# A change to a kernel

A Trainium2 kernel in raw Bass. Each change is traced through the code before it is run; then its result is given, and at the end why.

## The kernel

This version passes the check below.

~~~python
import concourse.bass as bass
from concourse import mybir
from contextlib import ExitStack
B = 512
D = 128
TABLES = 26
FEATURES = TABLES + 1
TILES = B // 128
LAST = TILES - 1
GROUPS = 32
BANK_GROUPS = GROUPS // 2
ROWS = COLS = FEATURES - 1
KTILES = 4
FIRST = FEATURES - 4 * KTILES
TURNS = [(range(FIRST + 4 * j, FIRST + 4 * j + 4), FIRST + 3 + 4 * j, j, 0) for j in range(4)] + [
    (range(7, 11), 10, 0, 14),
    (range(3, 7), 6, 1, 18),
    (range(1, 3), 2, 2, 22)]
SECOND_TURN = {j: n for n, (_, _, j, row) in enumerate(TURNS) if row}
BIAS_QUADRANT, BIAS_ROW = 3, 31
N1, N2 = 512, 256
K2 = N1 // 128
LOOKED_UP = [3, 4, 5, 7, 8, 10, 20, 24, 25]
LOOKED = len(LOOKED_UP)
VOCAB = 1000
VP = 125
VP_MAIN = VP // 16 * 16
VK = VOCAB // VP
FIRST_CHUNKS = 2
RING = 3
HOT_RING = 14
CHUNKS = KTILES + 1 + 2
CHUNK_RING = 2 * RING
SLOT_TABLE = [None] + LOOKED_UP + [f for f in range(TABLES) if f not in LOOKED_UP]
def dve_tiles(i):
    return VK - 1 - i % 2
def act_tiles_before(i):
    return i * VK - sum(dve_tiles(j) for j in range(i))
BANKS = [range(g, min(g + 4, FEATURES)) for g in range(LOOKED + 1, FEATURES, 4)]
def tower(nc, bottom, ids, hot_ids, tables, w1, w2, b2, w3, out):
    fp32, fp32r, i32 = mybir.dt.float32, mybir.dt.float32r, mybir.dt.int32
    ALU, ACT = mybir.AluOpType, mybir.ActivationFunctionType
    ctx = ExitStack()
    with ctx:
        def sb(name, shape, dt=fp32):
            return ctx.enter_context(nc.sbuf_tensor(name, shape, dt))
        def pb(name, shape):
            return ctx.enter_context(nc.psum_tensor(name, shape, fp32))
        def sem(name):
            return ctx.enter_context(nc.semaphore(name))
        idx = sb("idx", [128, TILES * TABLES], i32)
        hot = sb("hot", [128, RING, B], i32)
        row0 = sb("row0", [VP, 1], i32)
        row0f = sb("row0f", [VP, 1])
        minus_k = sb("minus_k", [VP, 2])
        tab = sb("tab", [128, RING, VK, D])
        tab_hi = sb("tab_hi", [VP, 2, VK, D], fp32r)
        tab_lo = sb("tab_lo", [VP, 2, VK, D], fp32r)
        square = sb("square", [VP, B])
        onehot = sb("onehot", [VP, HOT_RING, B], fp32r)
        bot = sb("bot", [128, TILES, D])
        emb = sb("emb", [128, 2, TABLES - LOOKED, D])
        embT_flat = sb("embT", [128, TILES * 128 * FEATURES + 8])
        embT = embT_flat[:, 0:TILES * 128 * FEATURES].rearrange("d (t p f) -> d t p f", p=128, f=FEATURES)
        bot_hi = sb("bot_hi", [128, TILES, 128], fp32r)
        bot_lo = sb("bot_lo", [128, TILES, 128], fp32r)
        sel = sb("sel", [128, len(TURNS), 4, 32])
        rows = sb("rows", [128, 2, COLS, GROUPS])
        prod_hi = sb("prod_hi", [128, KTILES, 128], fp32r)
        prod_lo = sb("prod_lo", [128, KTILES, 128], fp32r)
        w_hi = sb("w_hi", [128, CHUNKS, N1], fp32r)
        w_lo = sb("w_lo", [128, CHUNKS, N1], fp32r)
        b2s = sb("b2s", [1, N2])
        w3s = sb("w3s", [128, N2])
        b2_hi = sb("b2_hi", [1, N2], fp32r)
        b2_lo = sb("b2_lo", [1, N2], fp32r)
        ones = sb("ones", [128, 128])
        ones_r = sb("ones_r", [1, 128], fp32r)
        ident = sb("ident", [128, 128])
        h1 = sb("h1", [128, N1])
        h1T_hi = sb("h1T_hi", [128, K2, 128], fp32r)
        h1T_lo = sb("h1T_lo", [128, K2, 128], fp32r)
        h2w = sb("h2w", [128, N2])
        y = sb("y", [128, TILES])
        pT = [pb(f"pT{i}", [128, 512]) for i in range(2)]
        pG = [pb(f"pG{i}", [128, 2, 512]) for i in range(2)]
        pH1 = pb("pH1", [128, N1])
        pH2 = pb("pH2", [128, N2])
        s_ids = sem("s_ids")
        s_hotids = [sem(f"s_hotids{i}") for i in range(LOOKED)]
        s_tab = [sem(f"s_tab{i}") for i in range(LOOKED)]
        s_tab0_rest = sem("s_tab0_rest")
        s_bot = sem("s_bot")
        s_w = [sem(f"s_w{c}") for c in range(CHUNKS)]
        s_small = sem("s_small")
        s_b2 = sem("s_b2")
        s_ident0 = sem("s_ident0")
        s_ident = sem("s_ident")
        s_row0 = sem("s_row0")
        s_row0f = sem("s_row0f")
        s_rel = sem("s_rel")
        s_ones = sem("s_ones")
        s_pad = sem("s_pad")
        s_sel0 = sem("s_sel0")
        s_sel = sem("s_sel")
        s_prod1 = sem("s_prod1")
        s_row = [[sem(f"s_row{t}_{k}") for k in range(len(BANKS))] for t in range(TILES)]
        s_tabhi = sem("s_tabhi")
        s_tablo = sem("s_tablo")
        s_hotv = sem("s_hotv")
        s_sq = sem("s_sq")
        s_hota = sem("s_hota")
        s_look = sem("s_look")
        s_lookc = sem("s_lookc")
        s_bank = sem("s_bank")
        s_bankv = sem("s_bankv")
        s_banka = sem("s_banka")
        s_bothi = sem("s_bothi")
        s_botlo = sem("s_botlo")
        s_whi = sem("s_whi")
        s_wlo = sem("s_wlo")
        s_gram = sem("s_gram")
        s_rowsa = sem("s_rowsa")
        s_rowsv = sem("s_rowsv")
        s_turn = sem("s_turn")
        s_phi = sem("s_phi")
        s_plo = sem("s_plo")
        s_l1 = sem("s_l1")
        s_h1 = sem("s_h1")
        s_h1p = sem("s_h1p")
        s_h1hi = sem("s_h1hi")
        s_h1lo = sem("s_h1lo")
        s_l2 = sem("s_l2")
        s_y = sem("s_y")
        s_out = sem("s_out")
        block = ctx.enter_context(nc.Block())
        w1_hi, w1_lo = w_hi[:, 0:KTILES + 1, :], w_lo[:, 0:KTILES + 1, :]
        w2_hi, w2_lo = (w[:, KTILES + 1:, :].rearrange("p c (k n) -> p (c k) n", n=N2) for w in (w_hi, w_lo))
        def bank_slots(t, i):
            slots = BANKS[i]
            return embT[:, t, :, slots[0]:slots[-1] + 1].rearrange("d p f -> d f p")
        def bank(t, i):
            return pT[(t * len(BANKS) + i) % 2][:, 0:128 * len(BANKS[i])].rearrange(
                "d (f p) -> d f p", p=128)
        def hot_rows(i, k):
            return onehot[:, (i * VK + k) % HOT_RING, :]
        def wait_hot_free(engine, i, k):
            if i * VK + k >= HOT_RING:
                engine.wait_ge(s_look, i * VK + k - HOT_RING + 1)
        def chunk(c):
            table = (LOOKED + (c % CHUNK_RING) // 2) % RING
            return tab[:, table, VK // 2 * (c % 2):VK // 2 * (c % 2 + 1), :].rearrange("p k d -> p (k d)")
        def even(t, i):
            return (t * len(BANKS) + i) % 2 == 0
        def gram_blocks(t):
            return pG[t % 2][:, :, 0:BANK_GROUPS * COLS].rearrange("p b (i c) -> p b i c", c=COLS)
        def h1_turned(t, half):
            return pG[t % 2][:, half, 0:256].rearrange("p (k b) -> p k b", b=128)
        def products(t):
            return pG[t % 2][:, 0, :].rearrange("r (k p) -> r k p", p=128)
        def copy_rows(copy, t, half):
            return copy(rows[:, t % 2, :, BANK_GROUPS * half:BANK_GROUPS * (half + 1)],
                        gram_blocks(t)[:, half, :, :].rearrange("r i c -> r c i"))
        def h1_parts(t):
            if t < LAST:
                return [(pH1[:, :], slice(0, N1))]
            return [(pH1[:, 0:N1 // 2], slice(0, N1 // 2)), (pT[1][:, 0:N1 // 2], slice(N1 // 2, N1))]
        @block.sync
        def _(sp):
            def load_table(i, p0, p1, k0, k1, loaded):
                sp.dma_start(tab[p0:p1, i % RING, k0:k1, :], tables[LOOKED_UP[i]].rearrange(
                    "(p k) d -> p k d", k=VK)[p0:p1, k0:k1, :]).then_inc(loaded, 16)
            def load_lookup(i):
                if i >= RING:
                    sp.wait_ge(s_look, (i - RING + 1) * VK)
                sp.dma_start(hot[:, i % RING, :], hot_ids[i:i + 1, :].broadcast_to([128, B])).then_inc(s_hotids[i], 16)
                load_table(i, 0, VP_MAIN, 0, VK, s_tab[i])
                load_table(i, VP_MAIN, VP, 0, VK, s_tab[i])
            def load_weights(c):
                if c < CHUNK_RING:
                    sp.wait_ge(s_look, (LOOKED - RING + c // 2 + 1) * VK)
                else:
                    sp.wait_ge(s_wlo, c - CHUNK_RING + 1)
                if c <= KTILES:
                    dst, src = chunk(c), w1[:, c, :]
                else:
                    dst = chunk(c).rearrange("p (k n) -> p k n", n=N2)
                    src = w2.rearrange("(k p) n -> p k n", p=128)[:, 2 * (c - KTILES - 1):2 * (c - KTILES), :]
                sp.dma_start(dst, src).then_inc(s_w[c], 16)
            sp.dma_start(idx[:, :], ids.rearrange("(p t) f -> p (t f)", t=TILES)).then_inc(s_ids, 16)
            sp.wait_ge(s_ids, 16)
            load_table(0, 0, VP_MAIN, 0, VK // 2, s_tab[0])
            load_table(0, VP_MAIN, VP, 0, VK, s_tab[0])
            load_table(0, 0, VP_MAIN, VK // 2, VK, s_tab0_rest)
            sp.dma_start(bot[:, :, :], bottom.rearrange("(p t) d -> p t d", t=TILES)).then_inc(s_bot, 16)
            load_lookup(1)
            load_lookup(2)
            sp.dma_start(b2s[:, :], b2.unsqueeze(0)).then_inc(s_small, 16)
            sp.dma_start(w3s[:, :], w3.rearrange("n o -> o n").broadcast_to([128, N2])).then_inc(s_small, 16)
            for i in range(RING, LOOKED):
                load_lookup(i)
            for c in range(CHUNKS):
                load_weights(c)
            sp.wait_ge(s_y, TILES)
            sp.dma_start(out.rearrange("(p t) o -> p (t o)", t=TILES), y[:, :]).then_inc(s_out, 16)
            sp.wait_ge(s_out, 16)
        @block.gpsimd
        def _(pool):
            nc.gpsimd.iota(row0[:, :], [[0, 1]], base=0, channel_multiplier=VK).then_inc(s_row0, 1)
            nc.gpsimd.memset(ident[:, :], 0.0).then_inc(s_ident0, 1)
            pool.wait_ge(s_ident0, 1)
            nc.gpsimd.affine_select(out=ident[:, :], in_=ident[:, :], compare_op=ALU.not_equal, fill=1.0,
                                    base=0, pattern=[[-1, 128]], channel_multiplier=1).then_inc(s_ident, 1)
            pool.wait_ge(s_ids, 16)
            for t in range(TILES):
                for i, slots in enumerate(BANKS):
                    if t >= 2:
                        pool.wait_ge(s_bank, 1 + (t - 2) * len(BANKS) + i + 1)
                    for g in slots:
                        f = SLOT_TABLE[g]
                        c = t * TABLES + f
                        nc.gpsimd.indirect_dma_start(
                            out=emb[:, t % 2, g - LOOKED - 1, :], out_offset=None, in_=tables[f],
                            in_offset=bass.IndirectOffsetOnAxis(ap=idx[:, c:c + 1], axis=0),
                        ).then_inc(s_row[t][i], 16)
        @block.vector
        def _(dve):
            def copy_bank(t, i):
                if even(t, i):
                    dve.wait_ge(s_bank, 1 + t * len(BANKS) + i + 1)
                    nc.vector.tensor_copy(bank_slots(t, i), bank(t, i)).then_inc(s_bankv, 1)
            def subtract(lo, whole, hi):
                return nc.vector.tensor_tensor(lo, whole, hi, ALU.subtract)
            def low_products(t, part=None):
                ks = slice(0, KTILES) if part is None else slice(2 * part, 2 * part + 2)
                if t > 0:
                    dve.wait_ge(s_l1, t)
                else:
                    dve.wait_ge(s_prod1, 2)
                dve.wait_ge(s_phi, t + 1 if part is None else t + 2)
                subtract(prod_lo[0:127, ks, :], products(t)[0:127, ks, :], prod_hi[0:127, ks, :]).then_inc(s_plo, 1)
            def second_rows(t):
                dve.wait_ge(s_gram, 2 * t + 2)
                if t >= 2:
                    dve.wait_ge(s_turn, t - 1)
                copy_rows(nc.vector.tensor_copy, t, 1).then_inc(s_rowsv, 1)
            def low_weights(c0, c1):
                for c in range(c0, c1):
                    dve.wait_ge(s_whi, c + 1)
                    subtract(w_lo[:, c, :], chunk(c), w_hi[:, c, :]).then_inc(s_wlo, 1)
            def low_h1(t):
                for half in range(2):
                    dve.wait_ge(s_h1hi, 2 * t + half + 1)
                    if t > 0:
                        dve.wait_ge(s_l2, t)
                    subtract(h1T_lo[:, 2 * half:2 * half + 2, :], h1_turned(t, half),
                             h1T_hi[:, 2 * half:2 * half + 2, :]).then_inc(s_h1lo, 1)
            def layer3(t):
                dve.wait_ge(s_l2, t + 1)
                if t > 0:
                    dve.wait_ge(s_y, t)
                nc.vector.scalar_tensor_tensor(out=h2w[:, :], in0=pH2[:, :], scalar=0.0, in1=w3s[:, :],
                                               op0=ALU.max, op1=ALU.mult, accum_out=y[:, t:t + 1]).then_inc(s_y, 1)
            for m in range(2):
                nc.vector.memset(minus_k[:, m:m + 1], -float(VK - 2 + m))
            nc.vector.memset(ones[:, :], 1.0).then_inc(s_ones, 1)
            nc.vector.memset(embT_flat[:, TILES * 128 * FEATURES:], 0.0).then_inc(s_pad, 1)
            nc.vector.memset(prod_lo[:, :, :].bitcast(fp32), 0.0).then_inc(s_prod1, 1)
            nc.vector.memset(sel[:, :, :, :], 0.0).then_inc(s_sel0, 1)
            dve.wait_ge(s_row0, 1)
            nc.vector.tensor_copy(row0f[:, :], row0[:, :]).then_inc(s_row0f, 1)
            dve.wait_ge(s_sel0, 1)
            dve.wait_ge(s_ident, 1)
            for n, (_, features, j, row) in enumerate(TURNS):
                nc.vector.tensor_copy(sel[:, n, :, row:row + features], ident[:, :].rearrange(
                    "r (s f) -> r s f", f=32)[:, :, 0:features]).then_inc(s_sel, 1)
            dve.wait_ge(s_row0f, 1)
            for i in range(LOOKED):
                dve.wait_ge(s_hotids[i], 16)
                nc.vector.tensor_scalar(hot[0:VP, i % RING, :], hot[0:VP, i % RING, :], row0f[:, :], None,
                                        ALU.subtract).then_inc(s_rel, 1)
                dve.wait_ge(s_rel, i + 1)
                for k in range(dve_tiles(i)):
                    wait_hot_free(dve, i, k)
                    nc.vector.tensor_scalar(hot_rows(i, k), hot[0:VP, i % RING, :], float(k), None,
                                            ALU.is_equal).then_inc(s_hotv, 1)
                dve.wait_ge(s_tabhi, i + 2)
                if i >= 2:
                    dve.wait_ge(s_look, (i - 1) * VK)
                subtract(tab_lo[:, i % 2, :, :], tab[0:VP, i % RING, :, :], tab_hi[:, i % 2, :, :]).then_inc(s_tablo, 1)
                if 2 <= i < 2 + len(BANKS):
                    copy_bank(0, i - 2)
            low_weights(0, FIRST_CHUNKS)
            for i in range(LOOKED - 2, len(BANKS)):
                copy_bank(0, i)
            dve.wait_ge(s_bothi, 1)
            subtract(bot_lo[:, :, :], embT[:, :, :, 0], bot_hi[:, :, :]).then_inc(s_botlo, 1)
            dve.wait_ge(s_small, 32)
            nc.vector.tensor_copy(ones_r[:, :], ones[0:1, :]).then_inc(s_b2, 1)
            nc.vector.tensor_copy(b2_hi[:, :], b2s[:, :]).then_inc(s_b2, 1)
            dve.wait_ge(s_b2, 2)
            subtract(b2_lo[:, :], b2s[:, :], b2_hi[:, :]).then_inc(s_b2, 1)
            copy_bank(1, 0)
            copy_bank(1, 1)
            low_weights(2, 3)
            second_rows(0)
            copy_bank(1, 3)
            low_weights(3, KTILES + 1)
            low_products(0)
            low_weights(KTILES + 1, CHUNKS)
            second_rows(1)
            low_h1(0)
            layer3(0)
            low_products(1)
            copy_bank(2, 0)
            copy_bank(2, 2)
            low_h1(1)
            layer3(1)
            copy_bank(2, 4)
            second_rows(2)
            low_products(2)
            copy_bank(3, 1)
            low_h1(2)
            layer3(2)
            copy_bank(3, 3)
            second_rows(3)
            for part in range(2):
                low_products(3, part)
            low_h1(3)
            layer3(3)
        @block.scalar
        def _(act):
            def copy_bank(t, i):
                if not even(t, i):
                    act.wait_ge(s_bank, 1 + t * len(BANKS) + i + 1)
                    nc.scalar.copy(bank_slots(t, i), bank(t, i)).then_inc(s_banka, 1)
            def start_lookup(i):
                if i >= 2:
                    act.wait_ge(s_look, (i - 1) * VK)
                step = VK // 2 if i == 0 else VK
                for k in range(0, VK, step):
                    if k == 0:
                        act.wait_ge(s_tab[i], 32)
                    else:
                        act.wait_ge(s_tab0_rest, 16)
                    nc.scalar.copy(tab_hi[:, i % 2, k:k + step, :], tab[0:VP, i % RING, k:k + step, :]).then_inc(s_tabhi, 1)
                act.wait_ge(s_rel, i + 1)
                for k in range(dve_tiles(i), VK):
                    n = act_tiles_before(i) + k - dve_tiles(i)
                    if n > 0:
                        act.wait_ge(s_hota, n)
                    nc.scalar.activation(square[:, :], hot[0:VP, i % RING, :], ACT.Square,
                                         bias=minus_k[:, k - VK + 2:k - VK + 3]).then_inc(s_sq, 1)
                    act.wait_ge(s_sq, n + 1)
                    wait_hot_free(act, i, k)
                    nc.scalar.activation(hot_rows(i, k), square[:, :], ACT.Relu,
                                         bias=ones[0:VP, 0:1], scale=-1.0).then_inc(s_hota, 1)
            def high_weights(c0, c1):
                for c in range(c0, c1):
                    act.wait_ge(s_w[c], 16)
                    nc.scalar.copy(w_hi[:, c, :], chunk(c)).then_inc(s_whi, 1)
            def high_products(t, part=None):
                ks = slice(0, KTILES) if part is None else slice(2 * part, 2 * part + 2)
                if t > 0:
                    act.wait_ge(s_l1, t)
                act.wait_ge(s_turn, t + 1)
                nc.scalar.copy(prod_hi[0:127, ks, :], products(t)[0:127, ks, :]).then_inc(s_phi, 1)
            def first_rows(t):
                act.wait_ge(s_gram, 2 * t + 1)
                if t >= 2:
                    act.wait_ge(s_turn, t - 1)
                copy_rows(nc.scalar.copy, t, 0).then_inc(s_rowsa, 1)
            def relu(t, halves=(0, 1)):
                for half in halves:
                    act.wait_ge(s_l1, t + 1 if t < LAST else t + 1 + half)
                    if t > 0:
                        act.wait_ge(s_h1p, 2 * (t - 1) + half + 1)
                    cols = slice(N1 // 2 * half, N1 // 2 * (half + 1))
                    psum = pH1[:, cols] if t < LAST else h1_parts(t)[half][0]
                    nc.scalar.activation(h1[:, cols], psum, ACT.Relu).then_inc(s_h1, 1)
            def high_h1(t, halves=(0, 1)):
                for half in halves:
                    act.wait_ge(s_h1p, 2 * t + half + 1)
                    if t > 0:
                        act.wait_ge(s_l2, t)
                    nc.scalar.copy(h1T_hi[:, 2 * half:2 * half + 2, :], h1_turned(t, half)).then_inc(s_h1hi, 1)
            act.wait_ge(s_ids, 16)
            act.dma_start(hot[:, 0, :], hot_ids[0:1, :].broadcast_to([128, B])).then_inc(s_hotids[0], 16)
            act.wait_ge(s_ones, 1)
            nc.scalar.copy(prod_hi[:, :, :], ones[:, :].unsqueeze(1).broadcast_to([128, KTILES, 128])).then_inc(s_prod1, 1)
            start_lookup(0)
            for i in range(LOOKED):
                if i + 1 < LOOKED:
                    start_lookup(i + 1)
                else:
                    high_weights(0, FIRST_CHUNKS)
                if i == 0:
                    act.wait_ge(s_bank, 1)
                    nc.scalar.copy(embT[:, :, :, 0], pT[1][:, :].rearrange("d (t p) -> d t p", p=128)).then_inc(s_banka, 1)
                act.wait_ge(s_look, (i + 1) * VK)
                nc.scalar.copy(embT[:, :, :, 1 + i], pG[i % 2][:, 0, :].rearrange(
                    "d (t p) -> d t p", p=128)).then_inc(s_lookc, 1)
                if 0 < i <= len(BANKS):
                    copy_bank(0, i - 1)
            act.wait_ge(s_banka, 1)
            nc.scalar.copy(bot_hi[:, :, :], embT[:, :, :, 0]).then_inc(s_bothi, 1)
            copy_bank(1, 0)
            copy_bank(1, 1)
            high_weights(2, 3)
            first_rows(0)
            copy_bank(1, 2)
            high_weights(3, KTILES + 1)
            act.wait_ge(s_prod1, 2)
            high_products(0)
            copy_bank(1, 4)
            high_weights(KTILES + 1, CHUNKS)
            first_rows(1)
            relu(0)
            high_h1(0)
            high_products(1)
            copy_bank(2, 1)
            relu(1)
            copy_bank(2, 3)
            high_h1(1)
            first_rows(2)
            copy_bank(3, 0)
            high_products(2)
            relu(2)
            high_h1(2)
            copy_bank(3, 2)
            copy_bank(3, 4)
            first_rows(3)
            for part in range(2):
                high_products(3, part)
            for half in range(2):
                relu(3, [half])
                high_h1(3, [half])
        @block.tensor
        def _(pe):
            def transpose_bank(t, i):
                slots = BANKS[i]
                pe.wait_ge(s_row[t][i], 16 * len(slots))
                n = (t * len(BANKS) + i) // 2
                if not even(t, i):
                    pe.wait_ge(s_banka, 1 + n)
                elif n > 0:
                    pe.wait_ge(s_bankv, n)
                for m, g in enumerate(slots):
                    last = nc.tensor.transpose(bank(t, i)[:, m, :], emb[:, t % 2, g - LOOKED - 1, :], ident[:, :])
                last.then_inc(s_bank, 1)
            def gram(t, half, quarters=(0, 1)):
                if half == 0 and quarters[0] == 0:
                    copied = (t + 1) * len(BANKS)
                    pe.wait_ge(s_bankv, (copied + 1) // 2)
                    pe.wait_ge(s_banka, 1 + copied // 2)
                for i in range(BANK_GROUPS // 2 * quarters[0], BANK_GROUPS // 2 * (quarters[-1] + 1)):
                    for s in range(4):
                        p = GROUPS * s + half * BANK_GROUPS + i
                        first = (t * 128 + p) * FEATURES
                        last = nc.tensor.matmul(gram_blocks(t)[32 * s:32 * s + 32, half, i, :],
                                                embT_flat[:, first:first + 32], embT[:, t, p, 1:FEATURES],
                                                start=True, stop=True)
                if quarters[-1] == 1:
                    last.then_inc(s_gram, 1)
            def turn(t):
                if t == 0:
                    pe.wait_ge(s_sel, len(TURNS))
                pe.wait_ge(s_rowsa, t + 1)
                pe.wait_ge(s_rowsv, t + 1)
                for s in range(4):
                    for n, (columns, _, j, row) in enumerate(TURNS):
                        c = columns[0] - 1
                        last = nc.tensor.matmul(products(t)[32 * j:32 * j + 32, 0:len(columns), 32 * s:32 * s + 32],
                                                sel[:, n, s, :], rows[:, t % 2, c:c + len(columns), :],
                                                start=row == 0, stop=SECOND_TURN.get(j, n) == n)
                last.then_inc(s_turn, 1)
            def high_terms(psum, a_hi, b_hi, b_lo, start, ready):
                for k in range(b_hi.shape[1]):
                    ready(k)
                    nc.tensor.matmul(psum, a_hi[:, k, :], b_hi[:, k, :], start=start and k == 0, stop=False)
                    nc.tensor.matmul(psum, a_hi[:, k, :], b_lo[:, k, :], start=False, stop=False)
            def low_terms(psum, a_lo, b_hi, stop, ready):
                K = b_hi.shape[1]
                for k in range(K):
                    ready(k)
                    last = nc.tensor.matmul(psum, a_lo[:, k, :], b_hi[:, k, :], start=False, stop=stop and k == K - 1)
                return last
            def layer1_bottom(t):
                if t == 0:
                    pe.wait_ge(s_wlo, KTILES + 1)
                    pe.wait_ge(s_bothi, 1)
                    pe.wait_ge(s_botlo, 1)
                else:
                    pe.wait_ge(s_h1, 2 * t)
                for psum, cols in h1_parts(t):
                    high_terms(psum, bot_hi[:, t:t + 1, :], w1_hi[:, KTILES:, cols], w1_lo[:, KTILES:, cols], True,
                               lambda k: None)
                    low_terms(psum, bot_lo[:, t:t + 1, :], w1_hi[:, KTILES:, cols], False, lambda k: None)
            def parts_to(t, k):
                return t + 1 if t < LAST else t + 1 + k // 2
            def layer1_high(t, part, k0=0, k1=KTILES):
                psum, cols = part
                high_terms(psum, prod_hi[:, k0:k1, :], w1_hi[:, k0:k1, cols], w1_lo[:, k0:k1, cols], False,
                           lambda k: pe.wait_ge(s_phi, parts_to(t, k0 + k)))
            def layer1_low(t, part):
                psum, cols = part
                low_terms(psum, prod_lo, w1_hi[:, 0:KTILES, cols], True,
                          lambda k: pe.wait_ge(s_plo, parts_to(t, k))).then_inc(s_l1, 1)
            def layer1_products(t):
                for part in h1_parts(t):
                    layer1_high(t, part)
                    layer1_low(t, part)
            def transpose_h1(t, halves=(0, 1)):
                for half in halves:
                    pe.wait_ge(s_h1, 2 * t + half + 1)
                    for n in range(2):
                        col = 128 * (2 * half + n)
                        last = nc.tensor.transpose(h1_turned(t, half)[:, n, :], h1[:, col:col + 128], ident[:, :])
                    last.then_inc(s_h1p, 1)
            def layer2_high(t, half):
                if half == 0:
                    if t == 0:
                        pe.wait_ge(s_wlo, CHUNKS)
                        pe.wait_ge(s_b2, 3)
                    else:
                        pe.wait_ge(s_y, t)
                    nc.tensor.matmul(pH2[:, :], ones_r[:, :], b2_hi[:, :], start=True, stop=False)
                    nc.tensor.matmul(pH2[:, :], ones_r[:, :], b2_lo[:, :], start=False, stop=False)
                tiles = slice(2 * half, 2 * half + 2)
                high_terms(pH2[:, :], h1T_hi[:, tiles, :], w2_hi[:, tiles, :], w2_lo[:, tiles, :], False,
                           lambda k: pe.wait_ge(s_h1hi, 2 * t + half + 1))
            def layer2_low(t, half):
                tiles = slice(2 * half, 2 * half + 2)
                last = low_terms(pH2[:, :], h1T_lo[:, tiles, :], w2_hi[:, tiles, :], half == 1,
                                 lambda k: pe.wait_ge(s_h1lo, 2 * t + half + 1))
                if half == 1:
                    last.then_inc(s_l2, 1)
            def layer2(t):
                for half in range(2):
                    layer2_high(t, half)
                for half in range(2):
                    layer2_low(t, half)
            for i in range(LOOKED):
                if i >= 2:
                    pe.wait_ge(s_lookc, i - 1)
                for k in range(VK):
                    pe.wait_ge(s_tabhi, i + 1 if i == 0 and k < VK // 2 else i + 2)
                    if k < dve_tiles(i):
                        pe.wait_ge(s_hotv, i * VK - act_tiles_before(i) + k + 1)
                    else:
                        pe.wait_ge(s_hota, act_tiles_before(i) + k - dve_tiles(i) + 1)
                    nc.tensor.matmul(pG[i % 2][:, 0, :], tab_hi[:, i % 2, k, :], hot_rows(i, k),
                                     start=(k == 0), stop=False)
                pe.wait_ge(s_tablo, i + 1)
                for k in range(VK):
                    nc.tensor.matmul(pG[i % 2][:, 0, :], tab_lo[:, i % 2, k, :], hot_rows(i, k),
                                     start=False, stop=(k == VK - 1)).then_inc(s_look, 1)
                if i == 0:
                    pe.wait_ge(s_ident, 1)
                    pe.wait_ge(s_bot, 16)
                    for t in range(TILES):
                        last = nc.tensor.transpose(pT[1][:, 128 * t:128 * (t + 1)], bot[:, t, :], ident[:, :])
                    last.then_inc(s_bank, 1)
                elif i <= len(BANKS):
                    transpose_bank(0, i - 1)
            transpose_bank(1, 0)
            transpose_bank(1, 1)
            pe.wait_ge(s_lookc, LOOKED)
            pe.wait_ge(s_pad, 1)
            gram(0, 0)
            gram(0, 1)
            transpose_bank(1, 2)
            turn(0)
            transpose_bank(1, 3)
            transpose_bank(1, 4)
            layer1_bottom(0)
            whole, = h1_parts(0)
            gram(1, 0, [0])
            layer1_high(0, whole, 0, 2)
            gram(1, 0, [1])
            layer1_high(0, whole, 2, 4)
            gram(1, 1, [0])
            layer1_low(0, whole)
            gram(1, 1, [1])
            transpose_h1(0)
            turn(1)
            layer2(0)
            transpose_bank(2, 0)
            layer1_bottom(1)
            layer1_products(1)
            transpose_bank(2, 1)
            transpose_bank(2, 2)
            transpose_h1(1)
            transpose_bank(2, 3)
            layer2(1)
            transpose_bank(2, 4)
            gram(2, 0)
            gram(2, 1)
            transpose_bank(3, 0)
            turn(2)
            layer1_bottom(2)
            layer1_products(2)
            transpose_bank(3, 1)
            transpose_h1(2)
            layer2(2)
            transpose_bank(3, 2)
            transpose_bank(3, 3)
            transpose_bank(3, 4)
            gram(3, 0)
            gram(3, 1)
            layer1_bottom(3)
            turn(3)
            first, second = h1_parts(3)
            layer1_high(3, first)
            layer1_low(3, first)
            layer1_high(3, second)
            transpose_h1(3, [0])
            layer1_low(3, second)
            layer2_high(3, 0)
            transpose_h1(3, [1])
            layer2_low(3, 0)
            layer2_high(3, 1)
            layer2_low(3, 1)
def weight_rows():
    import numpy as np
    zero = FEATURES * (FEATURES - 1) // 2 + D + 1
    feature = [0] + [f + 1 for f in SLOT_TABLE[1:]]
    rows = np.full((4, 32, KTILES + 1), zero)
    place = {(f, g): (j, row + f, k) for columns, features, j, row in TURNS
             for k, g in enumerate(columns) for f in range(min(features, g))}
    for (f, g), at in place.items():
        a, b = sorted((feature[f], feature[g]))
        rows[at] = a * (2 * FEATURES - a - 1) // 2 + b - a - 1
    rows[BIAS_QUADRANT, BIAS_ROW, 0] = zero - 1
    rows = rows.reshape(128, KTILES + 1)
    rows[:, KTILES] = zero - 1 - D + np.arange(D)
    return rows
def kernel(**inputs):
    import numpy as np
    import concourse.bacc as bacc
    from concourse import mybir
    from concourse.bass_utils import run_bass_kernel_spmd as run
    nc = bacc.Bacc("TRN2", target_bir_lowering=False, num_devices=1)
    w1 = np.asarray(inputs["W_top1"])
    b1 = np.asarray(inputs["b_top1"])
    ids = np.asarray(inputs["ids"])
    arrays = {"bottom": inputs["r_bottom_output"], "ids": ids}
    arrays["hot_ids"] = ids.reshape(128, TILES, TABLES).transpose(2, 1, 0)[LOOKED_UP].reshape(LOOKED, B)
    arrays.update({f"tbl_{f}": inputs[f"tbl_{f}"] for f in range(TABLES)})
    arrays["w1"] = np.concatenate([w1, b1[None], np.zeros_like(b1[None])])[weight_rows()]
    arrays.update({"w2": inputs["W_top2"], "b2": inputs["b_top2"], "w3": inputs["W_top3"]})
    arrays = {name: np.ascontiguousarray(a) for name, a in arrays.items()}
    aps = {name: nc.dram_tensor(name, a.shape, mybir.dt.from_np(a.dtype), kind="ExternalInput").ap()
           for name, a in arrays.items()}
    out = nc.dram_tensor("out", (B, 1), mybir.dt.float32, kind="ExternalOutput").ap()
    tower(nc, aps["bottom"], aps["ids"], aps["hot_ids"], [aps[f"tbl_{f}"] for f in range(TABLES)],
          aps["w1"], aps["w2"], aps["b2"], aps["w3"], out)
    r = run(nc, [arrays], core_ids=[0])
    return r.results[0]["out"]
~~~

## The check

Each version is built for the chip and then run in the instruction-level simulator with its race detector on. The run must end, and the outputs must be finite and agree with the reference within bounds. A version can fail by a data race, a semaphore race, a deadlock, NaN or inf, wrong values, a read of memory that it has not written, or a refusal by the build. The simulator fills memory that was never written with NaN and refuses most reads of bytes that still belong to an earlier tile. The race detector takes semaphore waits and drains, with what follows from them, as order. Queue order serves between TensorE's matmuls and transposes, except in the row-tile case below; on another engine it does not order a compute instruction's write after an earlier compute instruction's read, whatever the distance. It also counts as data races, when nothing orders them, two engines on one PSUM bank and 32-partition quadrant, reads included; two matmuls from different row tiles of one tiling mode into one bank and quadrant; and two Pool instructions in which different Q7 cores both read or both write the same 16 partitions, the cores being counted from each operand's start partition. A wait on an engine's compute instruction covers its earlier compute instructions. Most reads of SBUF or PSUM bytes last written under another tensor's name are refused, padding included.

## Change 1, to the kernel above

~~~diff
--- before.py
+++ after.py
@@ -20,22 +20,26 @@
 BIAS_QUADRANT, BIAS_ROW = 3, 31
 N1, N2 = 512, 256
 K2 = N1 // 128
-LOOKED_UP = [3, 4, 5, 7, 8, 10, 20, 24, 25]
+LOOKED_UP = [3, 4, 5, 7, 2, 8, 10, 20, 24, 25]
 LOOKED = len(LOOKED_UP)
-VOCAB = 1000
 VP = 125
 VP_MAIN = VP // 16 * 16
-VK = VOCAB // VP
+VKS = [1250 // VP if f == 2 else 1000 // VP for f in LOOKED_UP]
+VK_KINDS = sorted(set(VKS))
+VK_MAX = max(VKS)
+ACT_KS = range(6, VK_MAX)
 FIRST_CHUNKS = 2
 RING = 3
 HOT_RING = 14
 CHUNKS = KTILES + 1 + 2
 CHUNK_RING = 2 * RING
 SLOT_TABLE = [None] + LOOKED_UP + [f for f in range(TABLES) if f not in LOOKED_UP]
+def before(i):
+    return sum(VKS[:i])
 def dve_tiles(i):
-    return VK - 1 - i % 2
+    return VKS[i] - 1 - i % 2 if VKS[i] == 8 else VKS[i] - 2
 def act_tiles_before(i):
-    return i * VK - sum(dve_tiles(j) for j in range(i))
+    return before(i) - sum(dve_tiles(j) for j in range(i))
 BANKS = [range(g, min(g + 4, FEATURES)) for g in range(LOOKED + 1, FEATURES, 4)]
 def tower(nc, bottom, ids, hot_ids, tables, w1, w2, b2, w3, out):
     fp32, fp32r, i32 = mybir.dt.float32, mybir.dt.float32r, mybir.dt.int32
@@ -50,12 +54,12 @@
             return ctx.enter_context(nc.semaphore(name))
         idx = sb("idx", [128, TILES * TABLES], i32)
         hot = sb("hot", [128, RING, B], i32)
-        row0 = sb("row0", [VP, 1], i32)
-        row0f = sb("row0f", [VP, 1])
-        minus_k = sb("minus_k", [VP, 2])
-        tab = sb("tab", [128, RING, VK, D])
-        tab_hi = sb("tab_hi", [VP, 2, VK, D], fp32r)
-        tab_lo = sb("tab_lo", [VP, 2, VK, D], fp32r)
+        row0 = sb("row0", [VP, len(VK_KINDS)], i32)
+        row0f = sb("row0f", [VP, len(VK_KINDS)])
+        minus_k = sb("minus_k", [VP, len(ACT_KS)])
+        tab = sb("tab", [128, RING, VK_MAX, D])
+        tab_hi = sb("tab_hi", [VP, 2, VK_MAX, D], fp32r)
+        tab_lo = sb("tab_lo", [VP, 2, VK_MAX, D], fp32r)
         square = sb("square", [VP, B])
         onehot = sb("onehot", [VP, HOT_RING, B], fp32r)
         bot = sb("bot", [128, TILES, D])
@@ -143,13 +147,13 @@
             return pT[(t * len(BANKS) + i) % 2][:, 0:128 * len(BANKS[i])].rearrange(
                 "d (f p) -> d f p", p=128)
         def hot_rows(i, k):
-            return onehot[:, (i * VK + k) % HOT_RING, :]
+            return onehot[:, (before(i) + k) % HOT_RING, :]
         def wait_hot_free(engine, i, k):
-            if i * VK + k >= HOT_RING:
-                engine.wait_ge(s_look, i * VK + k - HOT_RING + 1)
+            if before(i) + k >= HOT_RING:
+                engine.wait_ge(s_look, before(i) + k - HOT_RING + 1)
         def chunk(c):
             table = (LOOKED + (c % CHUNK_RING) // 2) % RING
-            return tab[:, table, VK // 2 * (c % 2):VK // 2 * (c % 2 + 1), :].rearrange("p k d -> p (k d)")
+            return tab[:, table, 4 * (c % 2):4 * (c % 2 + 1), :].rearrange("p k d -> p (k d)")
         def even(t, i):
             return (t * len(BANKS) + i) % 2 == 0
         def gram_blocks(t):
@@ -169,16 +173,16 @@
         def _(sp):
             def load_table(i, p0, p1, k0, k1, loaded):
                 sp.dma_start(tab[p0:p1, i % RING, k0:k1, :], tables[LOOKED_UP[i]].rearrange(
-                    "(p k) d -> p k d", k=VK)[p0:p1, k0:k1, :]).then_inc(loaded, 16)
+                    "(p k) d -> p k d", k=VKS[i])[p0:p1, k0:k1, :]).then_inc(loaded, 16)
             def load_lookup(i):
                 if i >= RING:
-                    sp.wait_ge(s_look, (i - RING + 1) * VK)
+                    sp.wait_ge(s_look, before(i - RING + 1))
                 sp.dma_start(hot[:, i % RING, :], hot_ids[i:i + 1, :].broadcast_to([128, B])).then_inc(s_hotids[i], 16)
-                load_table(i, 0, VP_MAIN, 0, VK, s_tab[i])
-                load_table(i, VP_MAIN, VP, 0, VK, s_tab[i])
+                load_table(i, 0, VP_MAIN, 0, VKS[i], s_tab[i])
+                load_table(i, VP_MAIN, VP, 0, VKS[i], s_tab[i])
             def load_weights(c):
                 if c < CHUNK_RING:
-                    sp.wait_ge(s_look, (LOOKED - RING + c // 2 + 1) * VK)
+                    sp.wait_ge(s_look, before(LOOKED - RING + c // 2 + 1))
                 else:
                     sp.wait_ge(s_wlo, c - CHUNK_RING + 1)
                 if c <= KTILES:
@@ -189,9 +193,9 @@
                 sp.dma_start(dst, src).then_inc(s_w[c], 16)
             sp.dma_start(idx[:, :], ids.rearrange("(p t) f -> p (t f)", t=TILES)).then_inc(s_ids, 16)
             sp.wait_ge(s_ids, 16)
-            load_table(0, 0, VP_MAIN, 0, VK // 2, s_tab[0])
-            load_table(0, VP_MAIN, VP, 0, VK, s_tab[0])
-            load_table(0, 0, VP_MAIN, VK // 2, VK, s_tab0_rest)
+            load_table(0, 0, VP_MAIN, 0, VKS[0] // 2, s_tab[0])
+            load_table(0, VP_MAIN, VP, 0, VKS[0], s_tab[0])
+            load_table(0, 0, VP_MAIN, VKS[0] // 2, VKS[0], s_tab0_rest)
             sp.dma_start(bot[:, :, :], bottom.rearrange("(p t) d -> p t d", t=TILES)).then_inc(s_bot, 16)
             load_lookup(1)
             load_lookup(2)
@@ -206,7 +210,8 @@
             sp.wait_ge(s_out, 16)
         @block.gpsimd
         def _(pool):
-            nc.gpsimd.iota(row0[:, :], [[0, 1]], base=0, channel_multiplier=VK).then_inc(s_row0, 1)
+            for n, vk in enumerate(VK_KINDS):
+                nc.gpsimd.iota(row0[:, n:n + 1], [[0, 1]], base=0, channel_multiplier=vk).then_inc(s_row0, 1)
             nc.gpsimd.memset(ident[:, :], 0.0).then_inc(s_ident0, 1)
             pool.wait_ge(s_ident0, 1)
             nc.gpsimd.affine_select(out=ident[:, :], in_=ident[:, :], compare_op=ALU.not_equal, fill=1.0,
@@ -261,13 +266,13 @@
                     dve.wait_ge(s_y, t)
                 nc.vector.scalar_tensor_tensor(out=h2w[:, :], in0=pH2[:, :], scalar=0.0, in1=w3s[:, :],
                                                op0=ALU.max, op1=ALU.mult, accum_out=y[:, t:t + 1]).then_inc(s_y, 1)
-            for m in range(2):
-                nc.vector.memset(minus_k[:, m:m + 1], -float(VK - 2 + m))
+            for m, k in enumerate(ACT_KS):
+                nc.vector.memset(minus_k[:, m:m + 1], -float(k))
             nc.vector.memset(ones[:, :], 1.0).then_inc(s_ones, 1)
             nc.vector.memset(embT_flat[:, TILES * 128 * FEATURES:], 0.0).then_inc(s_pad, 1)
             nc.vector.memset(prod_lo[:, :, :].bitcast(fp32), 0.0).then_inc(s_prod1, 1)
             nc.vector.memset(sel[:, :, :, :], 0.0).then_inc(s_sel0, 1)
-            dve.wait_ge(s_row0, 1)
+            dve.wait_ge(s_row0, len(VK_KINDS))
             nc.vector.tensor_copy(row0f[:, :], row0[:, :]).then_inc(s_row0f, 1)
             dve.wait_ge(s_sel0, 1)
             dve.wait_ge(s_ident, 1)
@@ -277,7 +282,8 @@
             dve.wait_ge(s_row0f, 1)
             for i in range(LOOKED):
                 dve.wait_ge(s_hotids[i], 16)
-                nc.vector.tensor_scalar(hot[0:VP, i % RING, :], hot[0:VP, i % RING, :], row0f[:, :], None,
+                nc.vector.tensor_scalar(hot[0:VP, i % RING, :], hot[0:VP, i % RING, :],
+                                        row0f[:, VK_KINDS.index(VKS[i]):VK_KINDS.index(VKS[i]) + 1], None,
                                         ALU.subtract).then_inc(s_rel, 1)
                 dve.wait_ge(s_rel, i + 1)
                 for k in range(dve_tiles(i)):
@@ -286,8 +292,9 @@
                                             ALU.is_equal).then_inc(s_hotv, 1)
                 dve.wait_ge(s_tabhi, i + 2)
                 if i >= 2:
-                    dve.wait_ge(s_look, (i - 1) * VK)
-                subtract(tab_lo[:, i % 2, :, :], tab[0:VP, i % RING, :, :], tab_hi[:, i % 2, :, :]).then_inc(s_tablo, 1)
+                    dve.wait_ge(s_look, before(i - 1))
+                subtract(tab_lo[:, i % 2, 0:VKS[i], :], tab[0:VP, i % RING, 0:VKS[i], :],
+                         tab_hi[:, i % 2, 0:VKS[i], :]).then_inc(s_tablo, 1)
                 if 2 <= i < 2 + len(BANKS):
                     copy_bank(0, i - 2)
             low_weights(0, FIRST_CHUNKS)
@@ -301,10 +308,9 @@
             dve.wait_ge(s_b2, 2)
             subtract(b2_lo[:, :], b2s[:, :], b2_hi[:, :]).then_inc(s_b2, 1)
             copy_bank(1, 0)
-            copy_bank(1, 1)
             low_weights(2, 3)
             second_rows(0)
-            copy_bank(1, 3)
+            copy_bank(1, 2)
             low_weights(3, KTILES + 1)
             low_products(0)
             low_weights(KTILES + 1, CHUNKS)
@@ -316,13 +322,12 @@
             copy_bank(2, 2)
             low_h1(1)
             layer3(1)
-            copy_bank(2, 4)
             second_rows(2)
             low_products(2)
-            copy_bank(3, 1)
+            copy_bank(3, 0)
             low_h1(2)
             layer3(2)
-            copy_bank(3, 3)
+            copy_bank(3, 2)
             second_rows(3)
             for part in range(2):
                 low_products(3, part)
@@ -336,21 +341,21 @@
                     nc.scalar.copy(bank_slots(t, i), bank(t, i)).then_inc(s_banka, 1)
             def start_lookup(i):
                 if i >= 2:
-                    act.wait_ge(s_look, (i - 1) * VK)
-                step = VK // 2 if i == 0 else VK
-                for k in range(0, VK, step):
+                    act.wait_ge(s_look, before(i - 1))
+                step = VKS[0] // 2 if i == 0 else VKS[i]
+                for k in range(0, VKS[i], step):
                     if k == 0:
                         act.wait_ge(s_tab[i], 32)
                     else:
                         act.wait_ge(s_tab0_rest, 16)
                     nc.scalar.copy(tab_hi[:, i % 2, k:k + step, :], tab[0:VP, i % RING, k:k + step, :]).then_inc(s_tabhi, 1)
                 act.wait_ge(s_rel, i + 1)
-                for k in range(dve_tiles(i), VK):
+                for k in range(dve_tiles(i), VKS[i]):
                     n = act_tiles_before(i) + k - dve_tiles(i)
                     if n > 0:
                         act.wait_ge(s_hota, n)
                     nc.scalar.activation(square[:, :], hot[0:VP, i % RING, :], ACT.Square,
-                                         bias=minus_k[:, k - VK + 2:k - VK + 3]).then_inc(s_sq, 1)
+                                         bias=minus_k[:, k - ACT_KS[0]:k - ACT_KS[0] + 1]).then_inc(s_sq, 1)
                     act.wait_ge(s_sq, n + 1)
                     wait_hot_free(act, i, k)
                     nc.scalar.activation(hot_rows(i, k), square[:, :], ACT.Relu,
@@ -397,22 +402,20 @@
                 if i == 0:
                     act.wait_ge(s_bank, 1)
                     nc.scalar.copy(embT[:, :, :, 0], pT[1][:, :].rearrange("d (t p) -> d t p", p=128)).then_inc(s_banka, 1)
-                act.wait_ge(s_look, (i + 1) * VK)
+                act.wait_ge(s_look, before(i + 1))
                 nc.scalar.copy(embT[:, :, :, 1 + i], pG[i % 2][:, 0, :].rearrange(
                     "d (t p) -> d t p", p=128)).then_inc(s_lookc, 1)
                 if 0 < i <= len(BANKS):
                     copy_bank(0, i - 1)
             act.wait_ge(s_banka, 1)
             nc.scalar.copy(bot_hi[:, :, :], embT[:, :, :, 0]).then_inc(s_bothi, 1)
-            copy_bank(1, 0)
             copy_bank(1, 1)
             high_weights(2, 3)
             first_rows(0)
-            copy_bank(1, 2)
             high_weights(3, KTILES + 1)
+            copy_bank(1, 3)
             act.wait_ge(s_prod1, 2)
             high_products(0)
-            copy_bank(1, 4)
             high_weights(KTILES + 1, CHUNKS)
             first_rows(1)
             relu(0)
@@ -420,15 +423,14 @@
             high_products(1)
             copy_bank(2, 1)
             relu(1)
+            high_h1(1)
             copy_bank(2, 3)
-            high_h1(1)
             first_rows(2)
-            copy_bank(3, 0)
             high_products(2)
             relu(2)
+            copy_bank(3, 1)
             high_h1(2)
-            copy_bank(3, 2)
-            copy_bank(3, 4)
+            copy_bank(3, 3)
             first_rows(3)
             for part in range(2):
                 high_products(3, part)
@@ -543,18 +545,18 @@
             for i in range(LOOKED):
                 if i >= 2:
                     pe.wait_ge(s_lookc, i - 1)
-                for k in range(VK):
-                    pe.wait_ge(s_tabhi, i + 1 if i == 0 and k < VK // 2 else i + 2)
+                for k in range(VKS[i]):
+                    pe.wait_ge(s_tabhi, i + 1 if i == 0 and k < VKS[0] // 2 else i + 2)
                     if k < dve_tiles(i):
-                        pe.wait_ge(s_hotv, i * VK - act_tiles_before(i) + k + 1)
+                        pe.wait_ge(s_hotv, before(i) - act_tiles_before(i) + k + 1)
                     else:
                         pe.wait_ge(s_hota, act_tiles_before(i) + k - dve_tiles(i) + 1)
                     nc.tensor.matmul(pG[i % 2][:, 0, :], tab_hi[:, i % 2, k, :], hot_rows(i, k),
                                      start=(k == 0), stop=False)
                 pe.wait_ge(s_tablo, i + 1)
-                for k in range(VK):
+                for k in range(VKS[i]):
                     nc.tensor.matmul(pG[i % 2][:, 0, :], tab_lo[:, i % 2, k, :], hot_rows(i, k),
-                                     start=False, stop=(k == VK - 1)).then_inc(s_look, 1)
+                                     start=False, stop=(k == VKS[i] - 1)).then_inc(s_look, 1)
                 if i == 0:
                     pe.wait_ge(s_ident, 1)
                     pe.wait_ge(s_bot, 16)
@@ -572,7 +574,6 @@
             transpose_bank(1, 2)
             turn(0)
             transpose_bank(1, 3)
-            transpose_bank(1, 4)
             layer1_bottom(0)
             whole, = h1_parts(0)
             gram(1, 0, [0])
@@ -591,9 +592,8 @@
             transpose_bank(2, 1)
             transpose_bank(2, 2)
             transpose_h1(1)
+            layer2(1)
             transpose_bank(2, 3)
-            layer2(1)
-            transpose_bank(2, 4)
             gram(2, 0)
             gram(2, 1)
             transpose_bank(3, 0)
@@ -605,7 +605,6 @@
             layer2(2)
             transpose_bank(3, 2)
             transpose_bank(3, 3)
-            transpose_bank(3, 4)
             gram(3, 0)
             gram(3, 1)
             layer1_bottom(3)
~~~

### Trace

1. The diff in order.
 - Constants: table 2 joins at position 4, so LOOKED becomes 10. VKS is [8,8,8,8,10,8,8,8,8,8]; `before(i)` gives 0,8,16,24,32,42,50,58,66,74,82. BANKS become 11–14, 15–18, 19–22, 23–26: four banks instead of five.
 - SBUF: row0/row0f two columns, minus_k four, tab/tab_hi/tab_lo ten tiles deep, emb 16 slots.
 - hot_rows, wait_hot_free, chunk: re-indexed through `before` or the literal 4.
 - SP loads: s_look thresholds and per-table k.
 - Pool: two iotas, s_row0 to 2.
 - DVE: memsets, scalar column, sliced tab_lo, copy_bank list.
 - ACT: start_lookup thresholds, minus_k index, copy_bank list, order of `high_h1(1)` and `copy_bank(2, 3)`.
 - PE: lookup loop, removed (t,4) transposes, `layer2(1)` ahead of bank (2,3).

2. Space, bytes per partition. idx 416, hot 6144, small columns 32, tab 15360, tab_hi and tab_lo 20480, square 2048, onehot 28672, bot 2048, emb 16384, embT 55328, bot_hi/lo 4096, sel 3584, rows 6656, prod 4096, weights 28672, b2s/w3s/b2 parts 4096, ones/ones_r/ident 1536, h1 group 6144, h2w 1024, y 16. The total is 206832 against about 208 KiB usable (the Trainium skill's SBUF page). It fits with about 6 KiB over.

3. Row bases. Pool writes `row0[:, n:n + 1]` with multipliers 8 and 10. Both operands start at partition 0 and touch different columns, so the same Q7 core serves the same partitions. `dve.wait_ge(s_row0, len(VK_KINDS))` waits for 2, the sum of both increments. row0f is copied whole, and `dve.wait_ge(s_row0f, 1)` precedes its use. Table 2 picks column 1, so the result is id − 10p, and k runs 0..9 over `(p k) d` with k=10: 125·10 = 1250 rows. That the input has exactly 1250 rows is not printed; the constant says so.

4. One-hot split. `dve_tiles` is 7,6,7,6,8,6,7,6,7,6. For table 4 ACT does k=8,9 with `minus_k` columns 2,3, set to −8 and −9. Odd i use 6,7 (columns 0,1); even 8-tile tables use 7 (column 1). Does ACT read minus_k unordered? ACT waits s_ones, incremented by a later DVE memset, and that wait covers the four earlier ones. PE's hotv threshold for i=4, k=0 is 32−6+1 = 27; DVE's tiles before it are 7+6+7+6 = 26. For hota at k=8 it is 6+1 = 7. Both agree.

5. Ring of 14 one-hots. Global index g overwrites g−14, and the wait is s_look ≥ g−13. Low matmuls increment s_look once each in global order, so the wait names the last reader. Can the ten-tile table lock the ring? Lookup 4's last tile, g=41, needs s_look ≥ 28, four low matmuls of lookup 3. Those need tablo 4, made by DVE in trip i=3 before trip 4, and lookup 3's one-hots, made earlier on both engines; PE's lookc ≥ 2 was met before `start_lookup(4)`. Lookup 5's last, g=49, needs 36, inside lookup 4's lows, whose inputs precede. The last lookup, g=81, needs 68, inside lookup 8. No cycle appears.

6. Tab ring. Load i waits `before(i-2)`, all of lookup i−3, whose low matmuls followed the ACT copy and DVE subtraction. tab_hi and tab_lo slot reuse waits `before(i-1)`, all of lookup i−2. Reads stop at VKS[i], so tiles 8 and 9 of a slot never loaded are not read. For i=0 the step is 4, giving tabhi 2; each later table gives one, matching i+2.

7. Weight chunks. chunk 0,1 lie in slot 1, 2,3 in slot 2, 4,5 in slot 0. Waits are before(8)=66, before(9)=74, before(10)=82: lookups 7, 8, 9 in slots 1, 2, 0. Correct slots. Chunk halves are tiles 0–3 and 4–7 on all 128 partitions, contiguous within a depth of 10, and written by the load before being read. Chunk 6 waits wlo ≥ 1, after both readers of chunk 0.

8. Bank parity with four banks: even i goes to pT[0] and DVE, odd i to pT[1] and ACT, on every tile. DVE's list is (0,0),(0,2) in loop trips 2 and 4, then (1,0),(1,2),(2,0),(2,2),(3,0),(3,2). ACT's is (0,1),(0,3) in trips 2 and 4, then (1,1),(1,3),(2,1),(2,3),(3,1),(3,3). Each is there once, in order. `range(LOOKED - 2, len(BANKS))` is range(8,4), empty, and nothing is lost by it. gram(t) needs bankv 2(t+1) and banka 1+2(t+1), exactly those totals. Pool's emb reuse waits s_bank for the same bank two tiles back; each s_row reaches 64.

9. Does the new order deadlock in tile 1? PE's (1,2) needs bankv 3, DVE's (1,0), which waits only on (1,0). DVE then does second_rows(0) before (1,2). turn(0) needs both row copies, and ACT's first_rows(0) precedes (1,3). PE's (1,3) needs banka 4, met by (1,1). ACT copies (1,3) before high_products(0); layer1_bottom(0) needs wlo 5, fed by `high_weights(3, KTILES + 1)`, issued ahead of that copy. gram(1) needs banka 5, so it follows. This closes.

10. Tiles 2 and 3. (2,2) needs bankv 5, DVE's (2,0), after low_products(1), which needs turn(1). transpose_h1(1) needs relu(1), after ACT's (2,1), already transposed. layer2(1) now needs high_h1(1), which ACT issues before (2,3); PE transposes (2,3) after layer2(1), so the reordering on both engines matches. gram(2) needs banka 7, with (2,3) copied before first_rows(2). For tile 3, DVE's (3,0) comes after low_products(2), when PE has already transposed it. ACT's (3,1) sits after relu(2) and before high_h1(2); PE issues transpose (3,1) before transpose_h1(2). (3,2) needs bankv 7 and (3,3) banka 8, both present.

11. PSUM handover at the end: layer1_bottom(3) writes pT[1], last used by bank (3,3), index 15, odd. gram(3) waited banka 9, so its ACT copy is done. Lookups 8 and 9 used pG[0] and pG[1]; gram(0) follows `s_lookc` ≥ 10, covering both.

12. Values. gram reads 32 slots from `first`, spilling into slots 0–4 of the next row; those are bottom and lookup slots, complete at lookc 10, and the final tail is padded. TURNS do not depend on LOOKED, and weight_rows maps through SLOT_TABLE, so moving table 2 to slot 5 also moves its weight rows. hot_ids is gathered with the same LOOKED_UP.

13. Forecast: no fault was found. The riskiest new access is ACT's write of one-hot tile 41 in the ten-tile lookup, closed by `engine.wait_ge(s_look, before(i) + k - HOT_RING + 1)`. What remains open is the unseen row count of table 2.

Verdict before the run: it passes the check (chance of passing: 89 in 100).

### Result

The version passed the check. It also gave the right result on a Trainium2 chip.

## Why change 1 passed

A near version deadlocked:

~~~text
DeadlockException: Deadlock detected!
simulate(): machine quiescent with 30 timeline(s) still parked — deadlock:
  core 0 I-109: parked on SemWait { wait: SyncWait { sync_type: semaphore, id: 184, ant_name: Some("s_y"), wait_mode: sem_ge_imm, wait_value: Some(4), wait_reg: None }, receive_overhead_ns: 0 }
  core 0 I-1694: parked on SemWait { wait: SyncWait { sync_type: semaphore, id: 181, ant_name: Some("s_h1hi"), wait_mode: sem_ge_imm, wait_value: Some(3), wait_reg: None }, receive_overhead_ns: 29 }
[cut]
~~~

From that version to this one:

~~~diff
--- before.py
+++ after.py
@@ -424,6 +424,6 @@
             copy_bank(2, 1)
             relu(1)
+            high_h1(1)
             copy_bank(2, 3)
-            high_h1(1)
             first_rows(2)
             high_products(2)
~~~

The easiest place to break it is the tile 1 and 2 handover between ACT and PE. The change moves `layer2(1)` ahead of `transpose_bank(2, 3)` on PE. `layer2_high(1, 0)` waits for `s_h1hi` ≥ 2·1+0+1 = 3, which only ACT's `high_h1(1)` supplies. ACT's `copy_bank(2, 3)` waits for `s_bank` ≥ 1+2·4+3+1 = 13, supplied by the PE transpose now behind `layer2(1)`. `high_h1(1)` stands before `copy_bank(2, 3)` on ACT, so the wait for 3 is met first and there is no cycle.

The near version has those two lines the other way round. ACT then stops at 13, PE at 3, and each holds what the other needs. The message shows a wait on `s_h1hi` for 3. DVE's `low_h1(1)` makes the same wait, so I-1694 is likely one of those two. The wait on `s_y` for 4 is SP's, before the output load-out, a consequence. The cut message does not print ACT's wait.

In the first kernel the copy came first safely, because PE issued `transpose_bank(2, 3)` before `layer2(1)`. The rule comes from the code: each queue stops at its first unmet wait.

The trace in hindsight. Step 10 decided it: it found that `layer2(1)` needs `high_h1(1)`, issued on ACT before bank (2,3), and that both engines were reordered alike. The near version's deadlock confirms that this pairing matters. The pass settles step 3's open doubt, the unprinted row count of table 2: 125·10 = 1250 rows gave the right result, in the simulator and on the chip. Step 13 named one-hot tile 41 as the riskiest access; its wait for 28 is right, though the shown fault lies in step 10's place.

To carry over. When work is moved past a transpose on PE, check that the engine which copies that transpose's bank does not wait for it ahead of the result PE now needs first; compute both wait values.
